# A change to a kernel

A Trainium2 kernel in raw Bass for eight cores. Each change is traced through the code before it is run; then its result is given, and at the end why.

## The inputs

The reference program's inputs, by name, type and shape, before any split over the cores:

~~~text
x: float32 [16, 128, 256]
ctx_2048: float32 [16, 128, 256]
mask_BxS2_bk0: bool [16, 128]
L0_attn_ln_g: float32 [256]
L0_attn_ln_b: float32 [256]
L0_attn_Wq: float32 [256, 256]
L0_attn_bq: float32 [256]
L0_attn_Wk: float32 [256, 256]
L0_attn_bk: float32 [256]
L0_attn_Wv: float32 [256, 256]
L0_attn_bv: float32 [256]
L0_attn_Wo: float32 [256, 256]
L0_attn_bo: float32 [256]
L0_xattn_norm_w: float32 [256]
L0_xattn_wq: float32 [256, 256]
L0_xattn_wk: float32 [256, 256]
L0_xattn_wv: float32 [256, 256]
L0_xattn_wo: float32 [256, 256]
L0_xattn_wg: float32 [256, 256]
L0_ffn_gate_w: float32 [8, 256]
L0_ffn_wd: float32 [8, 64, 256]
L0_ffn_bd: float32 [8, 64]
L0_ffn_wu: float32 [8, 256, 64]
L0_ffn_bu: float32 [8, 256]
L0_ffn_ws_d: float32 [64, 256]
L0_ffn_bs_d: float32 [64]
L0_ffn_ws_u: float32 [256, 64]
L0_ffn_bs_u: float32 [256]
~~~

## The kernel

This version passes the check below. Parts that the changes do not touch are left out, as marked.

~~~python
import concourse.bass as bass
from concourse import mybir
from contextlib import ExitStack
F32 = mybir.dt.float32
BF16 = mybir.dt.bfloat16
U8 = mybir.dt.uint8
ALU = mybir.AluOpType
ACT = mybir.ActivationFunctionType
AX = mybir.AxisListType
CORES = 8
BATCH = 16
NB = BATCH // CORES
P = 128
D = 256
KC = D // P
NH = 16
DH = D // NH
NR = 4
NJ = 2
HJ = NH // NJ
NE = 8
BD = 64
EC = NE * BD // P
HALF = KC * P
SCALE = DH ** -0.5
BIG = -1.0e30
EPS_LN = 1e-5
EPS_RMS = 1e-6
def decoder_layer(nc, x, ctx_in, mask_rows_in, mask_cols_in, cols_in, rows_in, wa_in, wo_a_in, wb_in, wdn_in,
                  wup_in, wsu_in, bsd_in, out):
    es = ExitStack()
    with es:
        def sb(name, shape, dt=F32):
            return es.enter_context(nc.sbuf_tensor(name, shape, dt))
        def sem(name):
            return es.enter_context(nc.semaphore(name))
        def each(name, shape, dt=F32):
            return [sb(f"{name}{b}", shape, dt) for b in range(NB)]
        def sems(names):
            return [[sem(f"{n}{b}") for b in range(NB)] for n in names.split()]
        identf = sb("identf", [P, P])
        identb = sb("identb", [P, P], BF16)
        ones = sb("ones", [P, P])
        warm_bf = sb("warm_bf", [P, P], BF16)
        neg_half = sb("neg_half", [P, 2])
        causal = sb("causal", [P, P], BF16)
        head_row = sb("head_row", [P, HJ, P], BF16)
        parity = sb("parity", [P, 2])
        other = sb("other", [P, 2])
        other_big = sb("other_big", [P, 2])
        expert_row = sb("expert_row", [P, EC, P], BF16)
        wa = sb("wa", [P, 3, KC, D])
        wo_a = sb("wo_a", [P, KC, D])
        wb = sb("wb", [P, 5, KC, D])
        wdn = sb("wdn", [P, KC, NE * BD + BD + NE])
        wup = sb("wup", [P, EC, D])
        wsu = sb("wsu", [P, D])
        vecs = sb("vecs", [P, 5 * KC + EC])
        g_col, b_col, nw_col = (vecs[:, i * KC:(i + 1) * KC] for i in range(3))
# ... lines 60 to 70 left out
        counted = sb("counted", [P, NB])
        key_bias = sb("key_bias", [P, NB])
        mask_t = each("mask_t", [P, 2, P])
        x_in, xn, x_bo = (each(n, [P, D]) for n in ("x_in", "xn", "x_bo"))
        c_t = sb("c_t", [P, NB, KC, P])
        t1, t2, t3 = (each(n, [P, KC, P]) for n in ("t1_", "t2_", "t3_"))
        q_a, q_b = (each(n, [P, KC, 2, P]) for n in ("q_a", "q_b"))
        k_a, k_b = (each(n, [P, KC, P]) for n in ("k_a", "k_b"))
        q_m, k_m = (each(n, [P, 2, KC, P], BF16) for n in ("q_m", "k_m"))
        v_a, v_b = (each(n, [P, NH // 2, 3, DH]) for n in ("v_a", "v_b"))
        den_a = sb("den_a", [P, 3, DH])
        den_b = each("den_b", [P, 3, DH])
        nm = each("nm", [P, NJ, HJ], BF16)
        nmt = each("nmt", [P, NJ, P], BF16)
        e = each("e", [P, NR, KC, 2, P])
        rec = each("rec", [P, HALF])
        o_t = each("o_t", [P, KC, P])
        y_a, y_b, z_b, gate, x1, xr, x2, x2_b, o_out = (each(n, [P, D]) for n in (
            "y_a", "y_b", "z_b", "gate", "x1_", "xr", "x2_", "x2_b", "o_out"))
        st_x, st_a, st_b, st_c = (each(n, [P, 6]) for n in ("st_x", "st_a", "st_b", "st_c"))
        mv_x, mv_a, mv_b, mv_c = (each(n, [P, 2]) for n in ("mv_x", "mv_a", "mv_b", "mv_c"))
        ve_x, ve_b, ve_c, rs_x, rs_b, rs_c = (each(n, [P, 1]) for n in ("ve_x", "ve_b", "ve_c", "rs_x", "rs_b", "rs_c"))
        ve_a, rs_a = (each(n, [P, 2]) for n in ("ve_a", "rs_a"))
        warm = sb("warm", [P, 1])
        lg, top8, is_above, is_second, count, taken, chosen, side, comb = (
            each(n, [P, NE]) for n in "lg top8 is_above is_second count taken chosen side comb".split())
        gap, above = (each(n, [P, 1]) for n in ("gap", "above"))
        rth = each("rth", [P, 3])
        comb4 = each("comb4", [P, 1 + 3, NE], BF16)
        comb4_t = each("comb4_t", [P, P], BF16)
        h, hc = (each(n, [P, EC, P]) for n in ("h", "hc"))
        hs = each("hs", [P, P])
        S = es.enter_context(nc.psum_tensor("S", [P, NR, KC, 2, P], F32))
        GA, GB = ([es.enter_context(nc.psum_tensor(f"{n}{b}", [P, 512], F32)) for b in range(NB)] for n in ("GA", "GB"))
        (vec_ld, mask_ld, c_ld, wqk_ld, wv_ld, woa_ld, rows_ld, wkv_ld, wqg_ld, wob_ld, wdn_ld, wup_ld,
         wsu_ld, bsd_ld) = (sem(n) for n in "vec_ld mask_ld c_ld wqk_ld wv_ld woa_ld rows_ld wkv_ld wqg_ld "
                            "wob_ld wdn_ld wup_ld wsu_ld bsd_ld".split())
        x_ld, = sems("x_ld")
        out_st = sem("out_st")
        (warm_ok, fill_ok, ident_ok, pattern_ok, bias_ok, keys_ok) = (
            sem(n) for n in "warm_ok fill_ok ident_ok pattern_ok bias_ok keys_ok".split())
        (max_mm, nm_ok, mt_mm, mt_sb, s_mm, e_ok, sum_mm, att_mm, o_ok, wo_mm) = sems(
            "max_mm nm_ok mt_mm mt_sb s_mm e_ok sum_mm att_mm o_ok wo_mm")
        (vex_ok, rsx_ok, xn_ok, xbo_ok, t1_mm, t1_sb, qka_mm, qka0_sb, qka1_sb, va_mm, va_sb, em_ok, vea_ok, rsa_ok,
         xr_ok) = sems("vex_ok rsx_ok xn_ok xbo_ok t1_mm t1_sb qka_mm qka0_sb qka1_sb va_mm va_sb em_ok vea_ok rsa_ok "
                       "xr_ok")
        (kb_mm, kb_sb, vb_mm, vb_sb, den_ok, km_ok, t2_mm, t2_sb, qb_mm, qm_ok, qb0_sb, qb1_sb, gate_mm, gate_ok, veb_ok, rsb_ok,
         x2_ok, x2b_ok) = sems("kb_mm kb_sb vb_mm vb_sb den_ok km_ok t2_mm t2_sb qb_mm qm_ok qb0_sb qb1_sb gate_mm gate_ok "
                               "veb_ok rsb_ok x2_ok x2b_ok")
        (t3_mm, t3_sb, lg_mm, lg_sb, h_mm, h_ok, hs_mm, hs_ok, gap_ok, rth_ok, comb_ok, ct_mm, ct_sb, ce_mm, hc_ok,
         up_mm, vec_ok, rsc_ok, out_ok) = sems(
             "t3_mm t3_sb lg_mm lg_sb h_mm h_ok hs_mm hs_ok gap_ok rth_ok comb_ok ct_mm ct_sb ce_mm hc_ok "
             "up_mm vec_ok rsc_ok out_ok")
        def job(n, j):
            return n * NJ + j + 1
        def chunks(t):
            return t.rearrange("p (c t) -> p c t", c=KC)
        def bank(r):
            return S[:, r, :, :, :].rearrange("p c a k -> p (c a k)")
        def up_bank(b):
            return (GA[0], bank(3))[b][:, 0:D]
        def spread_bank(b):
            return (GB[0], bank(1))[b]
        def flat(t):
            return t.rearrange("p c t -> p (c t)")
        def pairs(t):
            return t.rearrange("p (h a d) -> p h a d", a=2, d=DH)
        block = es.enter_context(nc.Block())
        @block.sync
        def _(sp):
            def load(dst, src, loaded):
                sp.dma_start(dst, src).then_inc(loaded, 16)
            load(x_in[0][:, :], x[0], x_ld[0])
            load(wa[:, 0:2], wa_in[:, 0:2], wqk_ld)
            load(x_in[1][:, :], x[1], x_ld[1])
            load(wa[:, 2], wa_in[:, 2], wv_ld)
            load(c_t[:, :, :, :], ctx_in, c_ld)
            load(wb[:, 2:4], wb_in[:, 2:4], wkv_ld)
            load(mask_u8[:, :, :].rearrange("p b k -> p (b k)"), mask_rows_in.to_broadcast([P, NB * P]), mask_ld)
            load(maskc_u8[:, :], mask_cols_in, mask_ld)
            load(wo_a[:, :, :], wo_a_in, woa_ld)
            load(row_bc[:, :, :].rearrange("p a n -> p (a n)"), rows_in.to_broadcast([P, 3 * D]), rows_ld)
            load(wb[:, 0:2], wb_in[:, 0:2], wqg_ld)
            load(wb[:, 4], wb_in[:, 4], wob_ld)
# ... lines 155 to 163 left out
        def _(pool):
            gp = nc.gpsimd
            def rstd(b, ve, rs, ve_ok, rs_ok):
                pool.wait_ge(ve_ok[b], 1)
                gp.tensor_tensor(rs[b][:, :], ve[b][:, :], neg_half[:, 0:rs[b].shape[1]], ALU.pow).then_inc(rs_ok[b], 1)
            def residual_a(b):
                if b == 0:
                    pool.wait_ge(rows_ld, 16)
                pool.wait_ge(xn_ok[b], 1)
                gp.tensor_tensor(x_bo[b][:, :], x_in[b][:, :], row_bc[:, 0, :], ALU.add).then_inc(xbo_ok[b], 1)
            def residual_c(b):
                pool.wait_ge(x2_ok[b], 1)
                gp.tensor_tensor(x2_b[b][:, :], x2[b][:, :], row_bc[:, 1, :], ALU.add).then_inc(x2b_ok[b], 1)
            def counted_keys(b):
                if b == 0:
                    pool.wait_ge(keys_ok, 1)
                gp.tensor_tensor(den_b[b][:, 0::2, :], den_a[:, 0::2, :],
                                 counted[:, b:b + 1].unsqueeze(1).to_broadcast([P, 2, DH]), ALU.mult).then_inc(den_ok[b], 1)
            def drop_later_keys(b, j):
                pool.wait_ge(e_ok[b], job(0, j))
                weights = e[b][:, 2 * j:2 * j + 2, :, :, :].rearrange("p r c a q -> p (r c a) q")
                gp.affine_select(out=weights, in_=weights, compare_op=ALU.is_ge, fill=0.0, base=0, pattern=[[0, HJ], [1, P]],
                                 channel_multiplier=-1).then_inc(em_ok[b], 1)
            gp.memset(identf[:, :], 0.0)
            gp.memset(identb[:, :], 0.0).then_inc(ident_ok, 1)
            pool.wait_ge(ident_ok, 1)
            for ident in (identf, identb):
                last = gp.affine_select(out=ident[:, :], in_=ident[:, :], compare_op=ALU.not_equal, fill=1.0,
                                        base=0, pattern=[[-1, P]], channel_multiplier=1)
            last.then_inc(ident_ok, 1)
            gp.memset(causal[:, :], 0.0)
            gp.memset(head_row[:, :, :], 1.0).then_inc(pattern_ok, 1)
            pool.wait_ge(fill_ok, 1)
            rstd(0, ve_x, rs_x, vex_ok, rsx_ok)
            pool.wait_ge(pattern_ok, 1)
            gp.affine_select(out=causal[:, :], in_=causal[:, :], compare_op=ALU.is_ge, fill=BIG,
                             base=0, pattern=[[-1, P]], channel_multiplier=1)
            gp.affine_select(out=head_row[:, :, :], in_=head_row[:, :, :], compare_op=ALU.is_equal, fill=0.0,
                             base=0, pattern=[[1, HJ], [0, P]], channel_multiplier=-1).then_inc(pattern_ok, 1)
            rstd(1, ve_x, rs_x, vex_ok, rsx_ok)
            for b in range(NB):
                gp.memset(v_a[b][:, :, 1, :], 0.0)
                gp.memset(v_b[b][:, :, 1, :], 0.0)
                gp.memset(den_b[b][:, 1, :], 0.0).then_inc(den_ok[b], 1)
            gp.memset(expert_row[:, :, :], 0.0).then_inc(pattern_ok, 1)
            for part in range(1 + 3):
                pool.wait_ge(pattern_ok, 3 + part)
                view = expert_row[:, :, :].rearrange("e j (a b) -> e j a b", a=2)
                gp.affine_select(out=view, in_=view, compare_op=ALU.not_equal, fill=0.5, base=NE * part,
                                 pattern=[[2, EC], [1, 2], [0, BD]], channel_multiplier=-1).then_inc(pattern_ok, 1)
            drop_later_keys(0, 0)
            drop_later_keys(0, 1)
# ... lines 216 to 223 left out
            rstd(0, ve_b, rs_b, veb_ok, rsb_ok)
            residual_c(0)
            rstd(1, ve_b, rs_b, veb_ok, rsb_ok)
            residual_c(1)
            rstd(0, ve_c, rs_c, vec_ok, rsc_ok)
            rstd(1, ve_c, rs_c, vec_ok, rsc_ok)
        @block.scalar
        def _(act):
            ac = nc.scalar
            act.dma_start(vecs[:, :], cols_in).then_inc(vec_ld, 16)
            act.wait_ge(fill_ok, 1)
            ac.activation(warm[:, :], neg_half[:, 0:1], ACT.Exp)
            act.wait_ge(vec_ld, 16)
            def normed_a(b):
                act.wait_ge(t1_mm[b], 1)
                ac.activation(t1[b][:, 0, :], GA[b][:, 0:P], ACT.Identity, scale=g_col[:, 0:1],
                              bias=b_col[:, 0:1]).then_inc(t1_sb[b], 1)
            def queries_keys_a(b):
                if b == 0:
                    act.wait_ge(bias_ok, 1)
                act.wait_ge(qka_mm[b], 1)
                for a in range(2):
                    ac.activation(q_a[b][:, 0, a, :], GB[b][:, 0:P], ACT.Identity, scale=parity[:, a:a + 1],
                                  bias=bq_par[:, 0, a:a + 1])
                ac.activation(k_a[b][:, 0, :], GB[b][:, P:2 * P], ACT.Identity, bias=bk_col[:, 0:1]).then_inc(qka0_sb[b], 1)
            def values_b(b):
                if b == 0:
                    act.wait_ge(keys_ok, 1)
                act.wait_ge(vb_mm[b], 1)
                ac.activation(v_b[b][:, :, 0::2, :], pairs((bank(1), GA[0])[b][:, 0:D]), ACT.Copy,
                              scale=valid[:, b:b + 1]).then_inc(vb_sb[b], 1)
            def keys_b(b):
                act.wait_ge(kb_mm[b], 1)
                ac.activation(flat(k_b[b][:, :, :]), (bank(0), GA[1])[b][:, 0:HALF], ACT.Copy).then_inc(kb_sb[b], 1)
            def turned_maxima(n, b, j):
                act.wait_ge(mt_mm[b], job(n, j))
                ac.activation(nmt[b][0:HJ, j, :], S[0:HJ, 2 * j, 0, 0, 0:P // 2].bitcast(BF16), ACT.Copy).then_inc(mt_sb[b], 1)
            def weights(n, b, j):
                act.wait_ge(s_mm[b], job(n, j))
                ac.activation(e[b][:, 2 * j:2 * j + 2, :, :, :].rearrange("p r c a q -> p (r c a q)"),
                              S[:, 2 * j:2 * j + 2, :, :, :].rearrange("p r c a q -> p (r c a q)"), ACT.Exp,
                              scale=SCALE, bias=(0.0, key_bias[:, b:b + 1])[n]).then_inc(e_ok[b], 1)
            def normed_b(b):
                act.wait_ge(t2_mm[b], 1)
                ac.activation(t2[b][:, 0, :], GA[b][:, 0:P], ACT.Copy, scale=nw_col[:, 0:1]).then_inc(t2_sb[b], 1)
            def queries_b(b):
                act.wait_ge(qb_mm[b], 1)
                for a in range(2):
                    last = ac.activation(q_m[b][:, a, 0, :], GB[b][:, 0:P], ACT.Identity,
                                         scale=parity[:, a:a + 1], bias=other[:, a:a + 1])
                last.then_inc(qm_ok[b], 1)
                for a in range(2):
                    last = ac.activation(q_b[b][:, 0, a, :], GB[b][:, 0:P], ACT.Copy, scale=parity[:, a:a + 1])
                last.then_inc(qb0_sb[b], 1)
            def gate_b(b):
                act.wait_ge(gate_mm[b], 1)
                ac.activation(gate[b][:, :], GA[b][:, 0:D], ACT.Tanh, scale=0.5).then_inc(gate_ok[b], 1)
            def share_of_two(b):
                act.wait_ge(gap_ok[b], 1)
                ac.activation(rth[b][:, 0:1], gap[b][:, :], ACT.Tanh, scale=0.5).then_inc(rth_ok[b], 1)
            def turned_x2():
                act.wait_ge(t3_mm[1], 1)
                ac.activation(t3[1][:, 0, :], GA[1][:, 0:P], ACT.Copy).then_inc(t3_sb[1], 1)
            def shared_inner(b):
                if b == 0:
                    act.wait_ge(bsd_ld, 16)
                act.wait_ge(hs_mm[b], 1)
                ac.activation(hs[b][0:BD, :], GB[b][0:BD, 0:P], ACT.Gelu, bias=bsd_col[:, :]).then_inc(hs_ok[b], 1)
            def inner(b):
                act.wait_ge(h_mm[b], 1)
                for j in range(EC):
                    last = ac.activation(h[b][:, j, :], GA[b][:, j * P:(j + 1) * P], ACT.Gelu, bias=bd_col[:, j:j + 1])
                last.then_inc(h_ok[b], 1)
            normed_a(0)
            queries_keys_a(0)
            normed_a(1)
            queries_keys_a(1)
            turned_maxima(0, 0, 0)
            turned_maxima(0, 0, 1)
            weights(0, 0, 0)
            weights(0, 0, 1)
            turned_maxima(0, 1, 0)
            turned_maxima(0, 1, 1)
            weights(0, 1, 0)
            weights(0, 1, 1)
            normed_b(0)
            keys_b(0)
            queries_b(0)
            values_b(0)
            gate_b(0)
            turned_maxima(1, 0, 0)
            keys_b(1)
            turned_maxima(1, 0, 1)
            values_b(1)
            weights(1, 0, 0)
            normed_b(1)
            weights(1, 0, 1)
            queries_b(1)
            gate_b(1)
            turned_maxima(1, 1, 0)
            turned_maxima(1, 1, 1)
            weights(1, 1, 0)
            weights(1, 1, 1)
            ac.activation(warm[:, :], neg_half[:, 0:1], ACT.Gelu)
            share_of_two(0)
            shared_inner(0)
            inner(0)
            turned_x2()
            share_of_two(1)
            inner(1)
            shared_inner(1)
        @block.vector
        def _(dve):
            v = nc.vector
            def statistics(b, y, st, mv, ve, ve_ok, rms=False):
                v.bn_stats(st[b][:, :], y[b][:, :])
                dve.drain()
                v.bn_aggr(mv[b][:, :], st[b][:, :])
                dve.drain()
                last = v.tensor_scalar(ve[b][:, 0:1], mv[b][:, 1:2], EPS_LN, None, ALU.add)
                if rms:
                    last = v.tensor_scalar(ve[b][:, 1:2], mv[b][:, 1:2], 1.0 + EPS_RMS, EPS_RMS * EPS_LN, ALU.mult, ALU.add)
                last.then_inc(ve_ok[b], 1)
            def normed(b, dst, y, mv, rs, i=0):
                return v.tensor_scalar(dst[b][:, :], y[b][:, :], mv[b][:, 0:1], rs[b][:, i:i + 1], ALU.subtract, ALU.mult)
            def statistics_x(b):
                dve.wait_ge(x_ld[b], 16)
                statistics(b, x_in, st_x, mv_x, ve_x, vex_ok)
            def norm_x(b):
                dve.wait_ge(rsx_ok[b], 1)
                normed(b, xn, x_in, mv_x, rs_x).then_inc(xn_ok[b], 1)
            def normed_a(b):
                dve.wait_ge(t1_mm[b], 1)
                v.tensor_scalar(t1[b][:, 1, :], GB[b][:, 0:P], g_col[:, 1:2], b_col[:, 1:2], ALU.mult,
                                ALU.add).then_inc(t1_sb[b], 1)
            def queries_keys_a(b):
                dve.wait_ge(qka_mm[b], 2)
                for a in range(2):
                    v.tensor_scalar(q_a[b][:, 1, a, :], GA[b][:, 0:P], parity[:, a:a + 1], bq_par[:, 1, a:a + 1], ALU.mult, ALU.add)
                v.tensor_scalar(k_a[b][:, 1, :], GA[b][:, P:2 * P], bk_col[:, 1:2], None, ALU.add).then_inc(qka1_sb[b], 1)
            def normed_b(b):
                dve.wait_ge(t2_mm[b], 1)
                v.tensor_scalar(t2[b][:, 1, :], GB[b][:, 0:P], nw_col[:, 1:2], None, ALU.mult).then_inc(t2_sb[b], 1)
            def queries_b(b):
                dve.wait_ge(qb_mm[b], 2)
                for a in range(2):
                    last = v.tensor_scalar(q_m[b][:, a, 1, :], GA[b][:, 0:P], parity[:, a:a + 1], other[:, a:a + 1],
                                           ALU.mult, ALU.add)
                last.then_inc(qm_ok[b], 1)
                for a in range(2):
                    last = v.tensor_scalar(q_b[b][:, 1, a, :], GA[b][:, 0:P], parity[:, a:a + 1], None, ALU.mult)
                last.then_inc(qb1_sb[b], 1)
            def values_a(b):
                if b == 0:
                    dve.wait_ge(rows_ld, 16)
                dve.wait_ge(va_mm[b], 1)
                v.tensor_tensor(v_a[b][:, :, 0::2, :], pairs(GA[b][:, 0:D]), pairs(row_bc[:, 2, :]), ALU.add).then_inc(va_sb[b], 1)
            def maxima(n, b, j):
                dve.wait_ge(max_mm[b], job(n, j))
                v.tensor_reduce(nm[b][:, j, :], S[:, 2 * j:2 * j + 2, :, :, :].rearrange("p r c a k -> p (r c a) k"),
                                op=ALU.max, axis=AX.X, negate=True).then_inc(nm_ok[b], 1)
            def attended(n, b):
                dve.wait_ge(sum_mm[b], n + 1)
                v.reciprocal(rec[b][:, :], GA[b][:, 0:HALF])
                dve.drain()
                dve.wait_ge(att_mm[b], n + 1)
                v.tensor_tensor(flat(o_t[b][:, :, :]), GB[b][:, 0:HALF], rec[b][:, :], ALU.mult).then_inc(o_ok[b], 1)
            def add_a(b):
                dve.wait_ge(xbo_ok[b], 1)
                dve.wait_ge(wo_mm[b], 1)
                v.tensor_tensor(y_a[b][:, :], GB[b][:, 0:D], x_bo[b][:, :], ALU.add)
                dve.drain()
                statistics(b, y_a, st_a, mv_a, ve_a, vea_ok, rms=True)
            def norm_a(b):
                dve.wait_ge(rsa_ok[b], 1)
                normed(b, xr, y_a, mv_a, rs_a, 1).then_inc(xr_ok[b], 1)
                normed(b, x1, y_a, mv_a, rs_a, 0)
            def masked_keys_b(b):
                dve.wait_ge(kb_sb[b], 1)
                for a in range(2):
                    last = v.scalar_tensor_tensor(out=k_m[b][:, a, :, :], in0=k_b[b][:, :, :], scalar=parity[:, a:a + 1],
                                                  in1=mask_t[b][:, a, :].unsqueeze(1).to_broadcast([P, KC, P]),
                                                  op0=ALU.mult, op1=ALU.add)
                last.then_inc(km_ok[b], 1)
            def add_b(b):
                dve.wait_ge(gate_ok[b], 1)
                dve.wait_ge(wo_mm[b], 2)
                v.scalar_tensor_tensor(out=z_b[b][:, :], in0=gate[b][:, :], scalar=1.0, in1=GB[b][:, 0:D],
                                       op0=ALU.add, op1=ALU.mult)
                dve.drain()
                v.scalar_tensor_tensor(out=y_b[b][:, :], in0=z_b[b][:, :], scalar=0.5, in1=x1[b][:, :],
                                       op0=ALU.mult, op1=ALU.add)
                dve.drain()
                statistics(b, y_b, st_b, mv_b, ve_b, veb_ok)
            def norm_b(b):
                dve.wait_ge(rsb_ok[b], 1)
                normed(b, x2, y_b, mv_b, rs_b).then_inc(x2_ok[b], 1)
            def turned_x2(b):
                dve.wait_ge(t3_mm[b], 1)
                if b == 0:
                    v.tensor_copy(t3[b][:, 0, :], GA[b][:, 0:P]).then_inc(t3_sb[b], 1)
                v.tensor_copy(t3[b][:, 1, :], GB[b][:, 0:P]).then_inc(t3_sb[b], 1)
            def logits(b):
                dve.wait_ge(lg_mm[b], 1)
                v.tensor_copy(lg[b][:, :], bank(1)[:, 0:NE]).then_inc(lg_sb[b], 1)
            def router_gap(b):
                dve.drain()
                v.max(top8[b][:, :], lg[b][:, :])
                largest, second = top8[b][:, 0:1], top8[b][:, 1:2]
                dve.drain()
                v.tensor_tensor(gap[b][:, :], largest, second, ALU.subtract).then_inc(gap_ok[b], 1)
                v.tensor_scalar(is_second[b][:, :], lg[b][:, :], second, None, ALU.is_equal)
                v.tensor_tensor(above[b][:, :], largest, second, ALU.is_gt)
                v.tensor_scalar(is_above[b][:, :], lg[b][:, :], second, None, ALU.is_gt)
# ... lines 438 to 456 left out
            def turned_weights(b):
                dve.wait_ge(ct_mm[b], 1)
                v.tensor_copy(comb4_t[b][0:4 * NE, :], bank(2)[0:4 * NE, 0:P // 2].bitcast(BF16)).then_inc(ct_sb[b], 1)
                v.tensor_scalar(hs[b][BD:BD + NE, :], bank(2)[0:NE, P // 2:P // 2 + P], 0.5, None, ALU.mult).then_inc(ct_sb[b], 1)
            def weighted(b):
                dve.wait_ge(h_ok[b], 1)
                dve.wait_ge(ce_mm[b], 1)
                for half in range(2):
                    v.tensor_tensor(flat(hc[b][:, 2 * half:2 * half + 2, :]), flat(h[b][:, 2 * half:2 * half + 2, :]),
                                    spread_bank(b)[:, 2 * half * P:(2 * half + 2) * P], ALU.mult).then_inc(hc_ok[b], 1)
            def statistics_c(b):
                dve.wait_ge(up_mm[b], 1)
                statistics(b, [up_bank(0), up_bank(1)], st_c, mv_c, ve_c, vec_ok)
            def norm_c(b):
                dve.wait_ge(rsc_ok[b], 1)
                normed(b, o_out, [up_bank(0), up_bank(1)], mv_c, rs_c).then_inc(out_ok[b], 1)
            def masks():
# ... lines 474 to 477 left out
                dve.drain()
                v.tensor_reduce(mask_any[:, :], mask_f[:, :, :], op=ALU.max, axis=AX.X)
                dve.drain()
                v.tensor_scalar(none_valid[:, :], mask_any[:, :], -1.0, 1.0, ALU.mult, ALU.add)
# ... lines 482 to 485 left out
                dve.drain()
                v.tensor_scalar(key_bias[:, :], counted[:, :], -BIG, BIG, ALU.mult, ALU.add).then_inc(keys_ok, 1)
                for b in range(NB):
                    for a in range(2):
                        v.tensor_scalar(mask_t[b][:, a, :], mask_f[:, b, :], other_big[:, a:a + 1], None, ALU.mult)
                dve.drain()
            v.memset(warm_bf[:, :], 1.0).then_inc(warm_ok, 1)
            v.memset(neg_half[:, :], -0.5)
            v.memset(ones[:, :], 1.0)
            v.memset(den_a[:, 0::2, :], 1.0)
            v.memset(den_a[:, 1, :], 0.0)
            for b in range(NB):
                v.memset(nmt[b][:, :, :], 0.0)
                v.memset(comb4_t[b][:, :], 0.0)
                last = v.memset(hs[b][:, :], 0.0)
            last.then_inc(fill_ok, 1)
            dve.wait_ge(ident_ok, 2)
            v.reduce_sum(parity[:, :], identf[:, :].rearrange("p (r a d) -> p a r d", a=2, d=DH), axis=AX.XY)
            statistics_x(0)
            norm_x(0)
            v.tensor_scalar(other[:, :], parity[:, :], -1.0, 1.0, ALU.mult, ALU.add)
            dve.wait_ge(vec_ld, 16)
            for k in range(KC):
                last = v.tensor_scalar(bq_par[:, k, :], parity[:, :], bq_col[:, k:k + 1], None, ALU.mult)
            last.then_inc(bias_ok, 1)
            normed_a(0)
            statistics_x(1)
            norm_x(1)
            normed_a(1)
            queries_keys_a(0)
# ... lines 516 to 562 left out
        def _(pe):
            mm = nc.tensor.matmul
            def project_t(dst, w, src, m):
                for k in range(KC):
                    last = mm(dst, w[:, k, m * P:(m + 1) * P], src[:, k, :], start=(k == 0), stop=(k == KC - 1))
                return last
            def project(dst, src, w):
                for k in range(KC):
                    last = mm(dst, src[:, k, :], w[:, k, :], start=(k == 0), stop=(k == KC - 1))
                return last
            def turn(banks, src):
                for k, dst in enumerate(banks):
                    last = nc.tensor.transpose(dst[:, 0:P], src[:, k * P:(k + 1) * P], identf[:, :])
                return last
            def high(t):
                return t.bitcast(BF16)[:, 1::2]
            def keep_clock(r, n):
                for _ in range(n):
                    mm(bank(r).rearrange("p (n k) -> p n k", k=P), warm_bf[:, :],
                       warm_bf[:, :].unsqueeze(1).to_broadcast([P, 4, P]), start=True, stop=True)
            def turn_x(b):
                pe.wait_ge(xn_ok[b], 1)
                turn((GA[b], GB[b]), xn[b]).then_inc(t1_mm[b], 1)
            def query_key_a(b, c):
                pe.wait_ge(t1_sb[b], 2)
                if b == 0:
                    pe.wait_ge(wqk_ld, 16)
                dst = (GB, GA)[c][b]
                project_t(dst[:, 0:P], wa[:, 0], t1[b], c)
                project_t(dst[:, P:2 * P], wa[:, 1], t1[b], c).then_inc(qka_mm[b], 1)
            def value_a(b):
                pe.wait_ge(qka1_sb[b], 1)
                if b == 0:
                    pe.wait_ge(wv_ld, 16)
                project(GA[b][:, 0:D], t1[b], wa[:, 2]).then_inc(va_mm[b], 1)
            def maxima_a(b, j):
                if j == 0:
                    if b == 0:
                        pe.wait_ge(pattern_ok, 2)
                    pe.wait_ge(qka0_sb[b], 1)
                    pe.wait_ge(qka1_sb[b], 1)
                if b == 1:
                    pe.wait_ge(e_ok[0], job(0, j))
                for r in (2 * j, 2 * j + 1):
                    mm(S[:, r, :, :, :].rearrange("p c a k -> p (c a) k"), identb[:, :],
                       causal[:, :].unsqueeze(1).to_broadcast([P, 4, P]), start=True, stop=False, skip_group_check=True)
                for c in range(KC):
                    for a in range(2):
                        for r in (2 * j, 2 * j + 1):
                            g = slice(32 * r, 32 * r + 32)
                            last = mm(S[:, r, c, a, :], high(q_a[b][g, c, a, :]), high(k_a[b][g, c, :]),
                                      start=False, stop=True, skip_group_check=True)
                last.then_inc(max_mm[b], 1)
            def turn_maxima(n, b, j):
                pe.wait_ge(nm_ok[b], job(n, j))
                nc.tensor.transpose(S[0:HJ, 2 * j, 0, 0, 0:P // 2].bitcast(BF16), nm[b][:, j, :], identb[:, :]).then_inc(mt_mm[b], 1)
            def scores(n, b, j):
                q, k = ((q_a, k_a), (q_b, k_b))[n]
                if n == 1:
                    pe.wait_ge(qb0_sb[b], 1)
                    pe.wait_ge(qb1_sb[b], 1)
                pe.wait_ge(mt_sb[b], job(n, j))
                for i, r in enumerate((2 * j, 2 * j + 1)):
                    for c in range(KC):
                        for a in range(2):
                            mm(S[:, r, c, a, :], head_row[:, 4 * i + 2 * c + a, :], nmt[b][:, j, :],
                               start=(c == 0 and a == 0), stop=False, skip_group_check=True)
                for c in range(KC):
                    for r in (2 * j, 2 * j + 1):
                        g = slice(32 * r, 32 * r + 32)
                        last = mm(S[:, r, c, :, :], k[b][g, c, :], q[b][g, c, :, :], start=False, stop=True,
                                  skip_group_check=True)
                last.then_inc(s_mm[b], 1)
            def attend(n, b):
                v_, den = ((v_a, den_a), (v_b, den_b[b]))[n]
                for a in range(2):
                    for r in range(NR):
                        last = mm(chunks(GA[b][32 * r:32 * r + 32, 0:HALF]), den[:, a:a + 2, :].rearrange("p a d -> p (a d)"),
                                  e[b][:, r, :, a, :], start=(a == 0), stop=(a == 1))
                last.then_inc(sum_mm[b], 1)
                for c in range(KC):
                    for a in range(2):
                        for r in range(NR):
                            last = mm(GB[b][32 * r:32 * r + 32, c * P:(c + 1) * P],
                                      v_[b][:, NR * c + r, a:a + 2, :].rearrange("p a d -> p (a d)"), e[b][:, r, c, a, :],
                                      start=(a == 0), stop=(a == 1))
                last.then_inc(att_mm[b], 1)
            def attend_a(b):
                pe.wait_ge(em_ok[b], NJ)
                pe.wait_ge(den_ok[b], 1)
                pe.wait_ge(va_sb[b], 1)
                attend(0, b)
            def out_a(b):
                pe.wait_ge(o_ok[b], 1)
                project(GB[b][:, 0:D], o_t[b], wo_a).then_inc(wo_mm[b], 1)
            def key_b(b):
                if b == 0:
                    pe.wait_ge(wkv_ld, 16)
                    pe.wait_ge(c_ld, 16)
                    pe.wait_ge(e_ok[1], job(0, 0))
                else:
                    pe.wait_ge(o_ok[1], 1)
                for c in range(KC):
                    last = project_t((bank(0), GA[1])[b][:, c * P:(c + 1) * P], wb[:, 2], c_t[:, b], c)
                last.then_inc(kb_mm[b], 1)
            def value_b(b):
                if b == 1:
                    pe.wait_ge(gate_ok[0], 1)
                project((bank(1), GA[0])[b][:, 0:D], c_t[:, b], wb[:, 3]).then_inc(vb_mm[b], 1)
            def turn_xr(b):
                if b == 1:
                    pe.wait_ge(kb_sb[1], 1)
                pe.wait_ge(xr_ok[b], 1)
                turn((GA[b], GB[b]), xr[b]).then_inc(t2_mm[b], 1)
            def query_b(b):
                if b == 0:
                    pe.wait_ge(wqg_ld, 16)
                pe.wait_ge(t2_sb[b], 2)
                for c, dst in enumerate((GB[b], GA[b])):
                    project_t(dst[:, 0:P], wb[:, 0], t2[b], c).then_inc(qb_mm[b], 1)
            def gate_b(b):
                pe.wait_ge(qb1_sb[b], 1)
                project(GA[b][:, 0:D], t2[b], wb[:, 1]).then_inc(gate_mm[b], 1)
            def maxima_b(b, j):
                if j == 0:
                    pe.wait_ge(qm_ok[b], 2)
                    pe.wait_ge(km_ok[b], 1)
                    if b == 0:
                        pe.wait_ge(kb_sb[0], 1)
                        pe.wait_ge(vb_sb[0], 1)
                pe.wait_ge(e_ok[1 - b], job(b, j))
                for c in range(KC):
                    for a in range(2):
                        for r in (2 * j, 2 * j + 1):
                            g = slice(32 * r, 32 * r + 32)
                            last = mm(S[:, r, c, a, :], q_m[b][g, a, c, :], k_m[b][g, a, c, :], start=True, stop=True,
                                      skip_group_check=True)
                last.then_inc(max_mm[b], 1)
            def attend_b(b):
                pe.wait_ge(e_ok[b], job(1, NJ - 1))
                pe.wait_ge(den_ok[b], 2)
                pe.wait_ge(gate_ok[b], 1)
                if b == 0:
                    pe.wait_ge(vb_sb[1], 1)
                attend(1, b)
            def out_b(b):
                if b == 0:
                    pe.wait_ge(wob_ld, 16)
                pe.wait_ge(o_ok[b], 2)
                project(GB[b][:, 0:D], o_t[b], wb[:, 4]).then_inc(wo_mm[b], 1)
            def turn_x2(b):
                pe.wait_ge(x2_ok[b], 1)
                turn((GA[b], GB[b]), x2[b]).then_inc(t3_mm[b], 1)
            def logits(b):
                if b == 0:
                    pe.wait_ge(wdn_ld, 16)
                else:
                    pe.wait_ge(lg_sb[0], 1)
                pe.wait_ge(t3_sb[b], 2)
                project(bank(1)[:, 0:NE], t3[b], wdn[:, :, NE * BD + BD:]).then_inc(lg_mm[b], 1)
            def down(b, part):
                for j in part:
                    for k in range(KC):
                        last = mm(GA[b][:, j * P:(j + 1) * P], wdn[:, k, j * P:(j + 1) * P], t3[b][:, k, :],
                                  start=(k == 0), stop=(k == KC - 1))
                if j == EC - 1:
                    last.then_inc(h_mm[b], 1)
            def shared_down(b):
                for k in range(KC):
                    last = mm(GB[b][0:BD, 0:P], wdn[:, k, NE * BD:NE * BD + BD], t3[b][:, k, :],
                              start=(k == 0), stop=(k == KC - 1))
                last.then_inc(hs_mm[b], 1)
            def turn_comb(b):
                if b == 0:
                    pe.wait_ge(e_ok[1], job(1, 1))
                else:
                    pe.wait_ge(ct_sb[0], 2)
                pe.wait_ge(comb_ok[b], 1)
                nc.tensor.transpose(bank(2)[0:NE, P // 2:P // 2 + P], comb[b][:, :], identf[:, :])
                nc.tensor.transpose(bank(2)[0:4 * NE, 0:P // 2].bitcast(BF16), comb4[b][:, :, :].rearrange("p a e -> p (a e)"),
                                    identb[:, :]).then_inc(ct_mm[b], 1)
            def spread(b):
                if b == 0:
                    pe.wait_ge(pattern_ok, 7)
                if b == 0:
                    pe.wait_ge(hs_ok[0], 1)
                pe.wait_ge(ct_sb[b], 1)
                for j in range(EC):
                    last = mm(spread_bank(b)[:, j * P:(j + 1) * P], expert_row[:, j, :], comb4_t[b][:, :], start=True, stop=True)
                last.then_inc(ce_mm[b], 1)
            def up_shared(b):
                if b == 0:
                    pe.wait_ge(wsu_ld, 16)
                pe.wait_ge(ct_sb[b], 2)
                pe.wait_ge(hs_ok[b], 1)
                mm(up_bank(b), hs[b][:, :], wsu[:, :], start=False, stop=False)
            def residual_c(b):
                pe.wait_ge(x2b_ok[b], 1)
                if b == 0:
                    pe.wait_ge(h_ok[0], 1)
                mm(up_bank(b), identf[:, :], x2_b[b][:, :], start=True, stop=False)
            def up(b, j):
                if b == 0:
                    pe.wait_ge(wup_ld, 16)
                pe.wait_ge(hc_ok[b], j // 2 + 1)
                last = mm(up_bank(b), hc[b][:, j, :], wup[:, j, :], start=False, stop=(j == EC - 1))
                if j == EC - 1:
                    last.then_inc(up_mm[b], 1)
            pe.wait_ge(warm_ok, 1)
            keep_clock(3, 10)
            pe.wait_ge(ident_ok, 2)
            turn_x(0)
            keep_clock(3, 2)
            query_key_a(0, 0)
            query_key_a(0, 1)
            turn_x(1)
            query_key_a(1, 0)
            maxima_a(0, 0)
            query_key_a(1, 1)
            maxima_a(0, 1)
            value_a(0)
            turn_maxima(0, 0, 0)
            value_a(1)
            scores(0, 0, 0)
            turn_maxima(0, 0, 1)
            keep_clock(3, 2)
            scores(0, 0, 1)
            maxima_a(1, 0)
            maxima_a(1, 1)
            turn_maxima(0, 1, 0)
            attend_a(0)
            scores(0, 1, 0)
            turn_maxima(0, 1, 1)
            out_a(0)
            scores(0, 1, 1)
            key_b(0)
            turn_xr(0)
            value_b(0)
            query_b(0)
            attend_a(1)
            maxima_b(0, 0)
            maxima_b(0, 1)
            gate_b(0)
            out_a(1)
            turn_maxima(1, 0, 0)
            key_b(1)
            scores(1, 0, 0)
            turn_maxima(1, 0, 1)
            value_b(1)
            turn_xr(1)
            scores(1, 0, 1)
            query_b(1)
            attend_b(0)
            maxima_b(1, 0)
            maxima_b(1, 1)
            gate_b(1)
            turn_maxima(1, 1, 0)
            keep_clock(1, 2)
            scores(1, 1, 0)
            out_b(0)
            turn_maxima(1, 1, 1)
            keep_clock(3, 2)
            scores(1, 1, 1)
            pe.wait_ge(e_ok[1], job(1, 0))
            keep_clock(0, 2)
            turn_x2(0)
            keep_clock(0, 2)
            logits(0)
            attend_b(1)
            shared_down(0)
            down(0, (0, 1))
            out_b(1)
            down(0, (2, 3))
            turn_comb(0)
            keep_clock(0, 6)
            spread(0)
            residual_c(0)
# ... lines 840 to 854 left out
def kernel(x, ctx_2048, mask_BxS2_bk0, L0_attn_ln_g, L0_attn_ln_b, L0_attn_Wq, L0_attn_bq, L0_attn_Wk,
# ... lines 856 to 861 left out
    A = np.asarray
    def k_rows(*ws):
        w = np.concatenate(ws, axis=1)
        return w.reshape(-1, P, w.shape[1]).transpose(1, 0, 2)
    def matrices(*ws):
        return np.stack([k_rows(w) for w in ws], axis=1)
    def columns(*vs):
        return np.concatenate([A(v).reshape(-1, P) for v in vs]).T
    wd, wu, mask = A(L0_ffn_wd), A(L0_ffn_wu), A(mask_BxS2_bk0)
    split = [
        ("x", A(x).reshape(CORES, NB, P, D)),
        ("ctx", A(ctx_2048).reshape(CORES, NB, P, KC, P).transpose(0, 4, 1, 3, 2)),
        ("mask_rows", mask.reshape(CORES, 1, NB * P)),
        ("mask_cols", mask.reshape(CORES, NB, P).transpose(0, 2, 1)),
    ]
# ... lines 877 to 889 left out
    for name, a in split + repeated:
# ... lines 891 to 893 left out
        args.append(nc.dram_tensor(f"in_{name}", own[0].shape, mybir.dt.from_np(own[0].dtype), kind="ExternalInput").ap())
    out = nc.dram_tensor("out", (NB, P, D), F32, kind="ExternalOutput").ap()
# ... lines 896 to 899 left out
~~~

## The check

Each version is built for the chip and then run in the instruction-level simulator with its race detector on. The run must end, and the outputs must be finite and agree with the reference within bounds. A version can fail by a data race, a semaphore race, a deadlock, NaN or inf, wrong values, a read of memory that it has not written, or a refusal by the build. The simulator fills memory that was never written with NaN and refuses most reads of bytes that still belong to an earlier tile.

## Change 1, to the kernel above

~~~diff
--- before.py
+++ after.py
@@ -18,6 +18,7 @@
 NR = 4
 NJ = 2
 HJ = NH // NJ
+HP = HJ // 2
 NE = 8
 BD = 64
 EC = NE * BD // P
@@ -44,7 +45,8 @@
         warm_bf = sb("warm_bf", [P, P], BF16)
         neg_half = sb("neg_half", [P, 2])
         causal = sb("causal", [P, P], BF16)
-        head_row = sb("head_row", [P, HJ, P], BF16)
+        head_row = sb("head_row", [P, HP, P], BF16)
+        head_of = sb("head_of", [P, HP])
         parity = sb("parity", [P, 2])
         other = sb("other", [P, 2])
         other_big = sb("other_big", [P, 2])
@@ -80,8 +82,8 @@
         v_a, v_b = (each(n, [P, NH // 2, 3, DH]) for n in ("v_a", "v_b"))
         den_a = sb("den_a", [P, 3, DH])
         den_b = each("den_b", [P, 3, DH])
-        nm = each("nm", [P, NJ, HJ], BF16)
-        nmt = each("nmt", [P, NJ, P], BF16)
+        nm = each("nm", [P, NJ, 2, 32], BF16)
+        nmt = each("nmt", [P, P], BF16)
         e = each("e", [P, NR, KC, 2, P])
         rec = each("rec", [P, HALF])
         o_t = each("o_t", [P, KC, P])
@@ -107,8 +109,8 @@
                             "wob_ld wdn_ld wup_ld wsu_ld bsd_ld".split())
         x_ld, = sems("x_ld")
         out_st = sem("out_st")
-        (warm_ok, fill_ok, ident_ok, pattern_ok, bias_ok, keys_ok) = (
-            sem(n) for n in "warm_ok fill_ok ident_ok pattern_ok bias_ok keys_ok".split())
+        (warm_ok, fill_ok, ident_ok, pattern_ok, bias_ok, keys_ok, head_ok, head_row_ok) = (
+            sem(n) for n in "warm_ok fill_ok ident_ok pattern_ok bias_ok keys_ok head_ok head_row_ok".split())
         (max_mm, nm_ok, mt_mm, mt_sb, s_mm, e_ok, sum_mm, att_mm, o_ok, wo_mm) = sems(
             "max_mm nm_ok mt_mm mt_sb s_mm e_ok sum_mm att_mm o_ok wo_mm")
         (vex_ok, rsx_ok, xn_ok, xbo_ok, t1_mm, t1_sb, qka_mm, qka0_sb, qka1_sb, va_mm, va_sb, em_ok, vea_ok, rsa_ok,
@@ -131,6 +133,10 @@
             return (GA[0], bank(3))[b][:, 0:D]
         def spread_bank(b):
             return (GB[0], bank(1))[b]
+        def half(j):
+            return slice(j * P // 2, (j + 1) * P // 2)
+        def turned(b, j):
+            return GB[b][half(j), 0:P // 2].bitcast(BF16)
         def flat(t):
             return t.rearrange("p c t -> p (c t)")
         def pairs(t):
@@ -191,15 +197,12 @@
                 last = gp.affine_select(out=ident[:, :], in_=ident[:, :], compare_op=ALU.not_equal, fill=1.0,
                                         base=0, pattern=[[-1, P]], channel_multiplier=1)
             last.then_inc(ident_ok, 1)
-            gp.memset(causal[:, :], 0.0)
-            gp.memset(head_row[:, :, :], 1.0).then_inc(pattern_ok, 1)
+            gp.memset(causal[:, :], 0.0).then_inc(pattern_ok, 1)
             pool.wait_ge(fill_ok, 1)
             rstd(0, ve_x, rs_x, vex_ok, rsx_ok)
             pool.wait_ge(pattern_ok, 1)
             gp.affine_select(out=causal[:, :], in_=causal[:, :], compare_op=ALU.is_ge, fill=BIG,
-                             base=0, pattern=[[-1, P]], channel_multiplier=1)
-            gp.affine_select(out=head_row[:, :, :], in_=head_row[:, :, :], compare_op=ALU.is_equal, fill=0.0,
-                             base=0, pattern=[[1, HJ], [0, P]], channel_multiplier=-1).then_inc(pattern_ok, 1)
+                             base=0, pattern=[[-1, P]], channel_multiplier=1).then_inc(pattern_ok, 1)
             rstd(1, ve_x, rs_x, vex_ok, rsx_ok)
             for b in range(NB):
                 gp.memset(v_a[b][:, :, 1, :], 0.0)
@@ -233,6 +236,8 @@
             act.dma_start(vecs[:, :], cols_in).then_inc(vec_ld, 16)
             act.wait_ge(fill_ok, 1)
             ac.activation(warm[:, :], neg_half[:, 0:1], ACT.Exp)
+            act.wait_ge(head_ok, 1)
+            ac.activation(head_row[:, :, :], head_of[:, :].unsqueeze(2).to_broadcast([P, HP, P]), ACT.Copy).then_inc(head_row_ok, 1)
             act.wait_ge(vec_ld, 16)
             def normed_a(b):
                 act.wait_ge(t1_mm[b], 1)
@@ -257,7 +262,7 @@
                 ac.activation(flat(k_b[b][:, :, :]), (bank(0), GA[1])[b][:, 0:HALF], ACT.Copy).then_inc(kb_sb[b], 1)
             def turned_maxima(n, b, j):
                 act.wait_ge(mt_mm[b], job(n, j))
-                ac.activation(nmt[b][0:HJ, j, :], S[0:HJ, 2 * j, 0, 0, 0:P // 2].bitcast(BF16), ACT.Copy).then_inc(mt_sb[b], 1)
+                ac.activation(nmt[b][half(j), :], turned(b, j), ACT.Copy).then_inc(mt_sb[b], 1)
             def weights(n, b, j):
                 act.wait_ge(s_mm[b], job(n, j))
                 ac.activation(e[b][:, 2 * j:2 * j + 2, :, :, :].rearrange("p r c a q -> p (r c a q)"),
@@ -380,7 +385,7 @@
                 v.tensor_tensor(v_a[b][:, :, 0::2, :], pairs(GA[b][:, 0:D]), pairs(row_bc[:, 2, :]), ALU.add).then_inc(va_sb[b], 1)
             def maxima(n, b, j):
                 dve.wait_ge(max_mm[b], job(n, j))
-                v.tensor_reduce(nm[b][:, j, :], S[:, 2 * j:2 * j + 2, :, :, :].rearrange("p r c a k -> p (r c a) k"),
+                v.tensor_reduce(nm[b][:, j, :, 0:HP], S[:, 2 * j:2 * j + 2, :, :, :].rearrange("p r c a k -> p r (c a) k"),
                                 op=ALU.max, axis=AX.X, negate=True).then_inc(nm_ok[b], 1)
             def attended(n, b):
                 dve.wait_ge(sum_mm[b], n + 1)
@@ -495,11 +500,13 @@
             v.memset(den_a[:, 0::2, :], 1.0)
             v.memset(den_a[:, 1, :], 0.0)
             for b in range(NB):
-                v.memset(nmt[b][:, :, :], 0.0)
+                v.memset(nm[b][:, :, :, :], 0.0)
                 v.memset(comb4_t[b][:, :], 0.0)
                 last = v.memset(hs[b][:, :], 0.0)
             last.then_inc(fill_ok, 1)
             dve.wait_ge(ident_ok, 2)
+            v.reduce_sum(head_of[:, :], identf[:, :].rearrange("p (r h) -> p h r", h=32)[:, 0:HP, :],
+                         axis=AX.X).then_inc(head_ok, 1)
             v.reduce_sum(parity[:, :], identf[:, :].rearrange("p (r a d) -> p a r d", a=2, d=DH), axis=AX.XY)
             statistics_x(0)
             norm_x(0)
@@ -615,22 +622,28 @@
                 last.then_inc(max_mm[b], 1)
             def turn_maxima(n, b, j):
                 pe.wait_ge(nm_ok[b], job(n, j))
-                nc.tensor.transpose(S[0:HJ, 2 * j, 0, 0, 0:P // 2].bitcast(BF16), nm[b][:, j, :], identb[:, :]).then_inc(mt_mm[b], 1)
+                if n == 1:
+                    pe.wait_ge(qb0_sb[b], 1)
+                nc.tensor.transpose(turned(b, j), nm[b][:, j, :, :].rearrange("p i h -> p (i h)"),
+                                    identb[:, :]).then_inc(mt_mm[b], 1)
             def scores(n, b, j):
                 q, k = ((q_a, k_a), (q_b, k_b))[n]
+                pe.wait_ge(nm_ok[b], job(n, j))
                 if n == 1:
                     pe.wait_ge(qb0_sb[b], 1)
                     pe.wait_ge(qb1_sb[b], 1)
-                pe.wait_ge(mt_sb[b], job(n, j))
-                for i, r in enumerate((2 * j, 2 * j + 1)):
-                    for c in range(KC):
-                        for a in range(2):
-                            mm(S[:, r, c, a, :], head_row[:, 4 * i + 2 * c + a, :], nmt[b][:, j, :],
-                               start=(c == 0 and a == 0), stop=False, skip_group_check=True)
                 for c in range(KC):
                     for r in (2 * j, 2 * j + 1):
                         g = slice(32 * r, 32 * r + 32)
-                        last = mm(S[:, r, c, :, :], k[b][g, c, :], q[b][g, c, :, :], start=False, stop=True,
+                        mm(S[:, r, c, :, :], k[b][g, c, :], q[b][g, c, :, :], start=(c == 0), stop=False,
+                           skip_group_check=True)
+                pe.wait_ge(mt_sb[b], job(n, j))
+                if n == 0 and b == 0 and j == 0:
+                    pe.wait_ge(head_row_ok, 1)
+                for h in range(HP):
+                    for r in (2 * j, 2 * j + 1):
+                        g = slice(32 * r, 32 * r + 32)
+                        last = mm(S[:, r, h // 2, h % 2, :], head_row[g, h, :], nmt[b][g, :], start=False, stop=True,
                                   skip_group_check=True)
                 last.then_inc(s_mm[b], 1)
             def attend(n, b):
@@ -782,16 +795,15 @@
             maxima_a(0, 1)
             value_a(0)
             turn_maxima(0, 0, 0)
-            value_a(1)
             scores(0, 0, 0)
             turn_maxima(0, 0, 1)
-            keep_clock(3, 2)
             scores(0, 0, 1)
+            value_a(1)
             maxima_a(1, 0)
             maxima_a(1, 1)
             turn_maxima(0, 1, 0)
+            scores(0, 1, 0)
             attend_a(0)
-            scores(0, 1, 0)
             turn_maxima(0, 1, 1)
             out_a(0)
             scores(0, 1, 1)
@@ -805,23 +817,21 @@
             gate_b(0)
             out_a(1)
             turn_maxima(1, 0, 0)
-            key_b(1)
             scores(1, 0, 0)
             turn_maxima(1, 0, 1)
+            scores(1, 0, 1)
+            key_b(1)
+            turn_xr(1)
             value_b(1)
-            turn_xr(1)
-            scores(1, 0, 1)
             query_b(1)
             attend_b(0)
             maxima_b(1, 0)
             maxima_b(1, 1)
             gate_b(1)
             turn_maxima(1, 1, 0)
-            keep_clock(1, 2)
             scores(1, 1, 0)
             out_b(0)
             turn_maxima(1, 1, 1)
-            keep_clock(3, 2)
             scores(1, 1, 1)
             pe.wait_ge(e_ok[1], job(1, 0))
             keep_clock(0, 2)
~~~

### Trace

1. Hunks in order.
 - New constant `HP` = 4.
 - `head_row` shrinks to [P, 4, P]; `head_of` [P, 4] is new.
 - `nm` becomes [P, NJ, 2, 32] and `nmt` becomes [P, P].
 - Semaphores `head_ok` and `head_row_ok` are added.
 - Helpers `half(j)` and `turned(b, j)` are added; the latter is a bf16 view of 64 partitions of `GB[b]`.
 - Pool: the `head_row` memset and select go, and the `pattern_ok` increments move to `causal`.
 - ACT builds `head_row` from `head_of`. `turned_maxima` reads `GB[b]` and writes `nmt[b][half(j), :]`.
 - DVE: the maxima output is [P, 2, 4]; the memset moves from `nmt` to `nm`; a reduce fills `head_of`.
 - PE: `turn_maxima` writes `GB[b]`. `scores` does its key-query products first and waits on `mt_sb` later.
 - PE call list: `value_a(1)`, `scores(0, 1, 0)`, `scores(1, 0, 1)`, `key_b(1)` and `turn_xr(1)` change places; three `keep_clock` calls go.
 - The ACT call list has no hunk. The hunk offsets around it are both +5, so its order stands.

2. `pattern_ok`. Does any count shift? The `causal` memset gives 1 and the `causal` select gives 2. The `expert_row` memset gives 3 and its four selects give 4 to 7. The waits for 2, 3 + part and 7 still match.

3. `head_of`. `identf` viewed as "p (r h) -> p h r" and cut to 4 gives [P, 4, 4]; the sum over r is 1 where p % 32 == h. DVE has waited `ident_ok` for 2. ACT waits `head_ok`, and PE waits `head_row_ok` before its first use in `scores(0, 0, 0)`. Every row group g then has a one in row h of `head_row[g, h, :]`. The writer precedes the reader at each hop.

4. `nm` layout. Maxima j writes `[:, j, i, 0:4]` for r = 2j + i and h = 2c + a. The other 28 columns per group hold the memset zeros, not NaN. Transposed, column 32i + h lands on partition 64j + 32i + h = 32r + h. That matches `nmt[b][g, :]` with g = 32r..32r+31. For j = 1, `half(1)` is 64..127, and r = 2 and 3 are 64..95 and 96..127. Is unwritten `nmt` read? Job j reads only its own half, which ACT has just filled. No.

5. Flags in `scores`. For bank r, c = 0 has start=True and writes 256 columns, clearing the whole 2 KiB bank's bits. c = 1 has start=False and overwrites where the bits are clear. The four maxima products then add at (h // 2, h % 2). Each bank r receives only row group r, so no two row tiles meet in a bank. The arithmetic stands. `nm_ok[b]` >= job covers the overwrite of S after the DVE read.

6. `turned` in `GB[b]`: who still reads that bank?
 - `turn_maxima(0, 0, 0)`: ACT's last GB[0] read is `queries_keys_a(0)`; `maxima_a(0, 0)` waited on `qka0_sb[0]`.
 - `turn_maxima(0, 0, 1)`: the ACT read of job 1 is covered by `mt_sb[0]` >= 1 inside `scores(0, 0, 0)`.
 - `turn_maxima(0, 1, 0)`: `maxima_a(1, 0)` waited on `qka0_sb[1]`.
 - `attend_a(0)` writes GB[0] after `mt_sb[0]` >= 2 in `scores(0, 0, 1)`.
 - `turn_maxima(1, 0, 0)`: ACT's `queries_b(0)` reads of GB[0] end at `qb0_sb[0]`, which is now waited. DVE's `normed_b(0)` read is covered by `t2_sb[0]` >= 2 in `query_b(0)`.
 - A bf16 transpose clears the bank's bits, as the Trainium skill's PSUM page states, but no accumulation group straddles one here. Output runs are 128 elements from an aligned start, so the pairs fall in whole words. ACT may read bf16 from PSUM.

7. First part of the PE order. `scores(0, 0, 0)` needs `mt_sb[0]` >= 1. ACT reaches `turned_maxima(0, 0, 0)` after `queries_keys_a(1)`, whose `qka_mm[1]` >= 1 comes from `query_key_a(1, 0)`, earlier on PE. Then `turn_maxima(0, 0, 1)` gives `mt_mm[0]` = 2, ACT gives `mt_sb[0]` = 2, and `scores(0, 0, 1)` proceeds. `value_a(1)` now comes after this. If DVE ran `values_a(1)` before `maxima(0, 0, 1)`, PE would stall on `nm_ok[0]` >= 2. The DVE call list is left out, so this remains open.

8. Image 1, first attention. `scores(0, 1, 0)` waits `mt_sb[1]` >= 1. ACT must first finish `weights(0, 0, 0)` and `weights(0, 0, 1)`, needing `s_mm[0]` 1 and 2, both already issued. `attend_a(0)` needs Pool's `em_ok[0]` = 2 from the same weights. `turn_maxima(0, 1, 1)` follows and feeds `turned_maxima(0, 1, 1)`. The printed queues have no cycle here.

9. Second attention, image 0. Does the new PE order agree with ACT's order?
 PE is now `turn_maxima(1, 0, 0)`, `scores(1, 0, 0)`, `turn_maxima(1, 0, 1)`, `scores(1, 0, 1)`, `key_b(1)`, `turn_xr(1)`, `value_b(1)`.
 ACT is `turned_maxima(1, 0, 0)`, `keys_b(1)`, `turned_maxima(1, 0, 1)`, `values_b(1)`, `weights(1, 0, 0)`.
 - `turn_maxima(1, 0, 0)` raises `mt_mm[0]` to 3; ACT copies and raises `mt_sb[0]` to 3.
 - `scores(1, 0, 0)` waits `mt_sb[0]` >= job(1, 0) = 3 and runs.
 - ACT now stands at `act.wait_ge(kb_mm[1], 1)` in `keys_b(1)`.
 - `turn_maxima(1, 0, 1)` raises `mt_mm[0]` to 4, if DVE delivers `nm_ok[0]` = 4.
 - `scores(1, 0, 1)` issues its products, then stops at `pe.wait_ge(mt_sb[b], job(n, j))` with job(1, 1) = 4.
 The fourth `mt_sb[0]` increment is in `turned_maxima(1, 0, 1)`, behind `keys_b(1)` on ACT. The only increment of `kb_mm[1]` is `last.then_inc(kb_mm[b], 1)` in `key_b(1)`, behind `scores(1, 0, 1)` on PE.

10. Can anything release this? `mt_sb[0]` is incremented only in `turned_maxima`, once per job. ACT's instruction stream is its own program order and a blocked wait holds everything behind it; PE likewise. In the old order `key_b(1)` stood before `scores(1, 0, 0)`, so ACT was freed in time. Now PE waits for ACT and ACT for PE, on every schedule.

11. A second cycle of the same kind. ACT's `values_b(1)` stands before `weights(1, 0, 0)` and needs `value_b(1)`, also behind `scores(1, 0, 1)`. That alone would be harmless, because `scores(1, 0, 1)` waits for no weights. The deciding cycle is the one through `keys_b(1)`.

12. Weighing. The layout, flags, GB reuse and new semaphores hold on the printed lines, and no race ahead of the stop was found. The circular wait between `scores(1, 0, 1)` and `keys_b(1)` is fixed by the two printed call lists and needs no hidden line. The run is expected to stop there, with PE on `mt_sb[0]` >= 4 and ACT on `kb_mm[1]` >= 1.

Verdict before the run: it deadlocks (chance of passing: 2 in 100).

### Result

The version deadlocked.

~~~text
DeadlockException: Deadlock detected!
simulate(): machine quiescent with 64 timeline(s) still parked — deadlock:
  core 0 I-138: parked on SemWait { wait: SyncWait { sync_type: semaphore, id: 203, ant_name: Some("veb_ok0"), wait_mode: sem_ge_imm, wait_value: Some(1), wait_reg: None }, receive_overhead_ns: 35 }
  core 0 I-203: parked on SemWait { wait: SyncWait { sync_type: semaphore, id: 176, ant_name: Some("kb_mm1"), wait_mode: sem_ge_imm, wait_value: Some(1), wait_reg: None }, receive_overhead_ns: 8 }
[cut]
~~~

## Trying a fix

Step 9 found this fault. I-203 is ACT parked in `keys_b(1)` on `kb_mm1` at least 1; I-138 is Pool's later `veb_ok0` wait, a consequence. PE's `mt_sb0` entry is likely among the cut ones. `key_b(1)` must precede `scores(1, 0, 1)`.

~~~diff
--- before.py
+++ after.py
@@ -819,7 +819,7 @@
             turn_maxima(1, 0, 0)
             scores(1, 0, 0)
+            key_b(1)
             turn_maxima(1, 0, 1)
             scores(1, 0, 1)
-            key_b(1)
             turn_xr(1)
             value_b(1)
~~~

`key_b(1)` now needs only `o_ok[1]`, already awaited by `out_a(1)`, so ACT passes `keys_b(1)` and gives `mt_sb[0]` = 4. Placing it before `turn_maxima(1, 0, 1)` also serves a left-out DVE order with `masked_keys_b(1)` ahead of `maxima(1, 0, 1)`. `value_b(1)` may stay later, as `values_b(1)` follows that increment. No count changes. The remaining risk is a hidden race in the reuse of `GB` or a numerical fault. Chance of passing: 88 in 100.

The patched version passed the check.

The run confirms that the move cures the circular wait; the patched version was not run on a chip. It adds no wait, but takes back part of the reordering: `key_b(1)` again precedes `scores(1, 0, 1)`. "must precede" is too strong, since ACT could instead call `turned_maxima(1, 0, 1)` before `keys_b(1)`, provided that the left-out DVE list does not put `masked_keys_b(1)` ahead of `maxima(1, 0, 1)`. The DVE order in the forecast was a guess at left-out lines. The printed lists show no second place.

## Why change 1 failed

The deciding rule comes from the code: each engine executes its own list in order, and a wait holds what follows. Before the change, `key_b(1)` on PE stood ahead of both second-attention `scores` calls of image 0, which protected ACT's unchanged order. The Trainium skill's hang page names an unsatisfiable set of semaphore waits as a cause of hangs. A chip would hang too (not run).

The trace in hindsight. The verdict was right, and steps 9 and 10 decided it by laying the PE and ACT lists side by side. The printed messages show ACT's wait but not PE's. If the left-out DVE list has `masked_keys_b(1)` ahead of `maxima(1, 0, 1)`, PE stops earlier, at `nm_ok[0]` >= 4 in `turn_maxima(1, 0, 1)`; `key_b(1)` is behind that stop too.

Step 11 is mislabelled. "A second cycle of the same kind" is false: `scores(1, 0, 1)` waits for no `e_ok` or `vb_sb`, so `values_b(1)` closes no cycle, as the step's own next sentences show.

Step 7 left the DVE list open. The stop in `keys_b(1)` settles it, since ACT had already passed `weights(0, 0, 1)`, which needs `scores(0, 0, 1)`.

Step 6 left out `turn_maxima(0, 1, 1)`, `turn_maxima(1, 0, 1)` and both second-attention jobs of image 1. The failing run stopped before the last two; the patched version keeps those lines and passed.

To carry over. When calls are reordered on one engine's list, write it beside the list of each engine that it waits for or releases, directly or through a third engine, and check that each wait's increment does not sit behind a call that the waiting engine has yet to release.
